# A change to a kernel

A Trainium2 kernel in Tile for eight cores. Each change is traced through the code before it is run; then its result is given, and at the end why.

## The inputs

From the reference program:

~~~python
kernel_name = 'mk_pixart_resid_d1_seqx_r4_7ef65d'
~~~

The reference program's inputs, by name, type and shape, before any split over the cores:

~~~text
x: bfloat16 [16, 128, 256]
ctx_1024: bfloat16 [16, 128, 256]
cond_1024: bfloat16 [16, 256]
L0_xcond_ln1_w: bfloat16 [256]
L0_xcond_ln1_b: bfloat16 [256]
L0_xcond_ln2_w: bfloat16 [256]
L0_xcond_ln2_b: bfloat16 [256]
L0_xcond_Wq: bfloat16 [1024, 256]
L0_xcond_Wkv: bfloat16 [2048, 256]
L0_xcond_Wo: bfloat16 [256, 1024]
L0_ffn_router_DE: bfloat16 [256, 8]
L0_ffn_w1_eDF: bfloat16 [8, 256, 704]
L0_ffn_w3_eDF: bfloat16 [8, 256, 704]
L0_ffn_w2_eFD: bfloat16 [8, 704, 256]
L0_ffn_ws1_DF: bfloat16 [256, 704]
L0_ffn_ws3_DF: bfloat16 [256, 704]
L0_ffn_ws2_FD: bfloat16 [704, 256]
~~~

## The kernel

This version passes the check below.

~~~python
import numpy as np
import ml_dtypes
import concourse.bass as bass
import concourse.tile as tile
from concourse import mybir
from concourse.libnrt import PhysicalAddress, get_dma_mask_from_physical, logical_to_physical_core_id
F32 = mybir.dt.float32
F16 = mybir.dt.float16
BF = mybir.dt.bfloat16
U32 = mybir.dt.uint32
I32 = mybir.dt.int32
ALU = mybir.AluOpType
ACT = mybir.ActivationFunctionType
AX = mybir.AxisListType
PSUM = bass.MemoryType.PSUM
ET = mybir.EngineType
B3 = ("core_a", "core_b", "hbm")
NF = 6
FT = 704 - 5 * 128
CAP = 64
def input_shard_spec():
    return {
        "x": (B3, None, None),
        "ctx_1024": (B3, None, None),
        "cond_1024": (B3, None),
    }
def kernel(tc: tile.TileContext, ins: dict, outs: list) -> None:
    nc = tc.nc
    x, ctx, cond = ins["x"], ins["ctx_1024"], ins["cond_1024"]
    out = outs[0]
    eye = np.eye(128, dtype=np.float32)
    ltri = np.triu(np.ones((128, 128), np.float32), 1)
    cb_np = np.concatenate([eye, ltri, np.ones((128, 128), np.float32), np.tile(np.arange(8) * CAP, (128, 1))], 1)
    cb_d = nc.inline_tensor(cb_np.astype(ml_dtypes.bfloat16), name="cb")
    cf_d = nc.inline_tensor(np.concatenate([eye, np.tile(np.arange(8, dtype=np.float32), (128, 1))], 1), name="cf")
    ci_d = nc.inline_tensor(np.tile(np.arange(8 * CAP), (128, 1)).astype(np.float16), name="ci")
    with (
        tc.tile_pool(name="w", bufs=1) as wp,
        tc.tile_pool(name="sb", bufs=2) as sb,
        tc.tile_pool(name="s3", bufs=4) as s3,
        tc.tile_pool(name="pb", bufs=4, space=PSUM) as pb,
    ):
        xin = wp.tile([128, 2, 256], BF, name="xin")
        cin = wp.tile([128, 2, 256], BF, name="cin")
        cb = wp.tile([128, 392], BF, name="cb_s")
        cf = wp.tile([128, 136], F32, name="cf_s")
        ci = wp.tile([128, 8 * CAP], F16, name="ci_s")
        pvr = wp.tile([6, 256], BF, name="pvr")
        wqT = wp.tile([128, 2, 1024], BF, name="wqT")
        wkvT = wp.tile([128, 2, 2048], BF, name="wkvT")
        wo = wp.tile([128, 2, 1024], BF, name="wo")
        rt = wp.tile([128, 2, 8], BF, name="rt")
        every = [wp.tile([128, 8, 256], BF, name=f"every{b}") for b in range(2)]
        res = [wp.tile([128, 256], BF, name=f"res{b}") for b in range(2)]
        nc.scalar.dma_start(out=xin[:], in_=x[:, :, :].rearrange("b p d -> p b d"))
        wq_d, wkv_d = ins["L0_xcond_Wq"], ins["L0_xcond_Wkv"]
        for d in range(2):
            nc.sync.dma_start_transpose(out=wqT[:, d, :], in_=wq_d[:, d * 128 : d * 128 + 128])
        nc.scalar.dma_start(out=cb[:], in_=cb_d[:, :])
        for i, n in enumerate(["ln2_w", "ln2_b", "ln1_w", "ln1_b"]):
            nc.gpsimd.dma_start(out=pvr[i : i + 1, :], in_=ins["L0_xcond_" + n][:].rearrange("(o d) -> o d", o=1))
        nc.scalar.dma_start(out=cin[:], in_=ctx[:, :, :].rearrange("b p d -> p b d"))
        nc.scalar.dma_start(out=pvr[4:6, :], in_=cond[:, :])
        for g in range(2):
            for d in range(2):
                nc.sync.dma_start_transpose(out=wkvT[:, d, g * 1024 : g * 1024 + 1024], in_=wkv_d[g * 1024 : g * 1024 + 1024, d * 128 : d * 128 + 128])
        nc.sync.dma_start(out=cf[:], in_=cf_d[:, :])
        nc.sync.dma_start(out=ci[:], in_=ci_d[:, :])
        nc.gpsimd.dma_start(out=rt[:], in_=ins["L0_ffn_router_DE"][:, :].rearrange("(t p) e -> p t e", p=128))
        nc.sync.dma_start(out=wo[:], in_=ins["L0_xcond_Wo"][:, :].rearrange("(t p) e -> p t e", p=128))
        identb, ltb, onesb, e64 = cb[:, 0:128], cb[:, 128:256], cb[:, 256:384], cb[:, 384:392]
        identf, iota8 = cf[:, 0:128], cf[:, 128:136]
        vv = nc.vector
        wu = wp.tile([128, 128], BF, name="wu")
        vv.memset(wu[:], 0.0)
        mhalf = wp.tile([128, 2], F32, name="mhalf")
        vv.memset(mhalf[:], -0.5)
        va = wp.tile([128, 4, 16, 65], BF, name="va")
        vv.memset(va[:, :, :, 64:65], 1.0)
        W1, W3, W2 = {}, {}, {}
        for e in [8, 0, 1, 2, 3, 4, 5, 6, 7]:
            w1 = wp.tile([128, 2, 768], BF, name=f"w1_{e}")
            w3 = wp.tile([128, 2, 768], BF, name=f"w3_{e}")
            w2 = wp.tile([128, NF, 256], BF, name=f"w2_{e}")
            if e < 8:
                s1, s3_, s2 = ins["L0_ffn_w1_eDF"][e], ins["L0_ffn_w3_eDF"][e], ins["L0_ffn_w2_eFD"][e]
            else:
                s1, s3_, s2 = ins["L0_ffn_ws1_DF"][:, :], ins["L0_ffn_ws3_DF"][:, :], ins["L0_ffn_ws2_FD"][:, :]
            vv.memset(w1[:, :, 704:768], 0.0)
            vv.memset(w3[:, :, 704:768], 0.0)
            vv.memset(w2[64:128, 5, :], 0.0)
            nc.sync.dma_start(out=w1[:, :, 0:704], in_=s1.rearrange("(t p) f -> p t f", p=128))
            nc.sync.dma_start(out=w3[:, :, 0:704], in_=s3_.rearrange("(t p) f -> p t f", p=128))
            nc.sync.dma_start(out=w2[:, 0:5, :], in_=s2[0:640, :].rearrange("(t p) d -> p t d", p=128))
            nc.sync.dma_start(out=w2[0:FT, 5, :], in_=s2[640:704, :])
            W1[e], W3[e], W2[e] = w1, w3, w2
        rtf = wp.tile([128, 2, 8], F32, name="rtf")
        lnf = wp.tile([128, 2, 6], F32, name="lnf")
        lsc = wp.tile([128, 2, 2], F32, name="lsc")
        lbi = wp.tile([128, 2, 2], F32, name="lbi")
        woT = wp.tile([128, 8, 256], BF, name="woT")
        kvT = [wp.tile([128, 2, 256], BF, name=f"kvT{b}") for b in range(2)]
        qT = [wp.tile([128, 8, 128], BF, name=f"qT{b}") for b in range(2)]
        kT = [wp.tile([128, 8, 256], BF, name=f"kT{b}") for b in range(2)]
        x2 = [wp.tile([128, 256], F32, name=f"x2_{b}") for b in range(2)]
        xn = [wp.tile([128, 256], BF, name=f"xn{b}") for b in range(2)]
        xnT = [wp.tile([128, 2, 128], BF, name=f"xnT{b}") for b in range(2)]
        mask = [wp.tile([128, 8], BF, name=f"mask{b}") for b in range(2)]
        Dg = [wp.tile([128, 8 * CAP], BF, name=f"Dg{b}") for b in range(2)]
        DT = [wp.tile([128, 4, 128], BF, name=f"DT{b}") for b in range(2)]
        on = [wp.tile([128, 16, 64], BF, name=f"on{b}") for b in range(2)]
        rcs = wp.tile([128, 32], F32, name="rcs")
        okc = wp.tile([128, 3], BF, name="okc")
        vcopy, acopy = vv.tensor_copy, nc.scalar.copy
        wue = wp.tile([128, 1], BF, name="wue")
        def transp(dst3, srcs, eng):
            p = pb.tile([128, 8, 128], BF, tag="pb", name="tp")
            for i, s in enumerate(srcs):
                nc.tensor.transpose(p[:, i, :], s, identb)
            eng(dst3, p[:, 0 : len(srcs), :])
        def rstd(mv, mul, add):
            t = s3.tile([128, 1], F32, name="rst")
            r = s3.tile([128, 1], F32, name="r")
            vv.tensor_scalar(t[:], mv[:, 1:2], mul, add, ALU.mult, ALU.add)
            nc.gpsimd.tensor_tensor(r[:], t[:], mhalf[:, 0:1], ALU.pow)
            return r
        def ln_stat(b, j):
            src = (cin, xin)[j]
            st = s3.tile([128, 6], F32, name="st")
            mv = s3.tile([128, 2], F32, name="mv")
            vv.bn_stats(st[:], src[:, b, :])
            vv.bn_aggr(mv[:], st[:])
            r = rstd(mv, *((1.0, 1e-5), (1.0 + 1e-5, 1e-10))[j])
            return b, j, src, mv, r
        def ln_norm(z):
            b, j, src, mv, r = z
            n = s3.tile([128, 256], BF, name="n")
            vv.tensor_scalar(n[:], src[:, b, :], mv[:, 0:1], r[:], ALU.subtract, ALU.mult)
            return b, j, n
        def ln_T(z, engs="va"):
            b, j, n = z
            p = pb.tile([128, 2, 128], BF, tag="pb", name="tpk")
            for d in range(2):
                nc.tensor.transpose(p[:, d, :], n[:, d * 128 : d * 128 + 128], identb)
            for d in range(2):
                sc = lnf[:, d, 2:3] if j == 0 else lsc[:, b, d : d + 1]
                bi = lnf[:, d, 3:4] if j == 0 else lbi[:, b, d : d + 1]
                dst = kvT[b][:, d, j * 128 : j * 128 + 128]
                if engs[d] == "v":
                    vv.tensor_scalar(dst, p[:, d, :], sc, bi, ALU.mult, ALU.add)
                else:
                    nc.scalar.activation(dst, p[:, d, :], ACT.Identity, bias=bi, scale=sc)
        def proj_q(b, u, eng):
            p = pb.tile([128, 4, 128], F32, tag="pb", name="pq")
            for i in range(4):
                t = u * 4 + i
                for d in range(2):
                    nc.tensor.matmul(p[:, i, :], wqT[:, d, t * 128 : t * 128 + 128], kvT[b][:, d, 128:256], start=d == 0, stop=d == 1)
            eng(qT[b][:, u * 4 : u * 4 + 4, :], p[:])
        def proj_k(b, u, eng):
            p = pb.tile([128, 2, 256], F32, tag="pb", name="pk")
            for i in range(2):
                t = u * 2 + i
                for d in range(2):
                    nc.tensor.matmul(p[:, i, :], wkvT[:, d, t * 128 : t * 128 + 128], kvT[b][:, d, :], start=d == 0, stop=d == 1)
            eng(kT[b][:, u * 2 : u * 2 + 2, :], p[:])
        def proj_v(b, j, g, eng):
            p = pb.tile([128, 512], F32, tag="pb", name="pv_")
            for d in range(2):
                nc.tensor.matmul(p[:], kvT[b][:, d, j * 128 : j * 128 + 128], wkvT[:, d, 1024 + g * 512 : 1536 + g * 512], start=d == 0, stop=d == 1)
            eng(va[:, b * 2 + j, g * 8 : g * 8 + 8, 0:64], p[:].rearrange("p (h f) -> p h f", f=64))
        pa_cm = tc.tile_pool(name="pa", bufs=2, space=PSUM)
        pa = pa_cm.__enter__()
        PTs = {}
        def S(b, g):
            ps = pa.tile([128, 2, 2, 2, 128], F32, tag="pa", name="ps")
            for i in range(2):
                t = g * 2 + i
                for kt in range(2):
                    for par in range(2):
                        rows = slice(par * 64, par * 64 + 64)
                        nc.tensor.matmul(ps[:, par, i, kt, :], kT[b][rows, t, kt * 128 : kt * 128 + 128], qT[b][rows, t, :], start=True, stop=True)
            PT = s3.tile([128, 2, 2, 2, 128], BF, tag="PT", name="PT")
            nc.scalar.activation(PT[:], ps[:], ACT.Exp, scale=0.125)
            PTs[b, g] = PT
        def AV(b, g):
            PT = PTs.pop((b, g))
            po = pb.tile([128, 4, 65], F32, tag="pb", name="po")
            for h in range(4):
                for kt in range(2):
                    nc.tensor.matmul(po[:, h, :], PT[:, h % 2, h // 2, kt, :], va[:, b * 2 + kt, g * 4 + h, :], start=kt == 0, stop=kt == 1)
            rc = rcs[:, b * 16 + g * 4 : b * 16 + g * 4 + 4].unsqueeze(2)
            vv.reciprocal(rc, po[:, :, 64:65])
            vv.tensor_tensor(on[b][:, g * 4 : g * 4 + 4, :], po[:, :, 0:64], rc.broadcast_to([128, 4, 64]), ALU.mult)
        ots = {}
        def on_T(b, half):
            if half == 0:
                ots[b] = sb.tile([128, 8, 128], BF, tag="ot", name="ot")
            onf = on[b][:].rearrange("p h f -> p (h f)")
            transp(ots[b][:, half * 4 : half * 4 + 4, :], [onf[:, t * 128 : t * 128 + 128] for t in range(half * 4, half * 4 + 4)], vcopy)
        xfs = {}
        def postA1(b):
            ot = ots[b]
            pw = pb.tile([128, 256], F32, tag="pb", name="pw")
            for t in range(8):
                nc.tensor.matmul(pw[:], ot[:, t, :], woT[:, t, :], start=t == 0, stop=t == 7)
            vv.tensor_tensor(x2[b][:], pw[:], xin[:, b, :], ALU.add)
            st = s3.tile([128, 6], F32, name="st")
            vv.bn_stats(st[:], x2[b][:])
            mv = s3.tile([128, 2], F32, name="mv")
            vv.bn_aggr(mv[:], st[:])
            xfs[b] = mv, rstd(mv, 1.0, 1e-5)
        def postA2(b):
            mv, r = xfs[b]
            xf = sb.tile([128, 256], F32, tag="xf", name="xf")
            vv.tensor_scalar(xf[:], x2[b][:], mv[:, 0:1], r[:, 0:1], ALU.subtract, ALU.mult)
            nc.gpsimd.tensor_copy(xn[b][:], xf[:])
            xfs[b] = xf
        xfTs = {}
        def postB(b):
            xf = xfs[b]
            xfT = sb.tile([128, 2, 128], F32, tag="xfT", name="xfT")
            p = pb.tile([128, 2, 128], F32, tag="pb", name="tpf")
            for d in range(2):
                nc.tensor.transpose(p[:, d, :], xf[:, d * 128 : d * 128 + 128], identf)
            vv.tensor_copy(xfT[:], p[:])
            nc.scalar.copy(xnT[b][:], p[:])
            xfTs[b] = xfT
        ixs, gts = {}, {}
        def postC(b):
            xfT = xfTs[b]
            pr = pb.tile([128, 8], F32, tag="pb", name="pr")
            for d in range(2):
                nc.tensor.matmul(pr[:], xfT[:, d, :], rtf[:, d, :], start=d == 0, stop=d == 1)
            m8 = sb.tile([128, 8], F32, name="m8")
            vv.max(m8[:], pr[:])
            ix = sb.tile([128, 8], U32, name="ix")
            vv.max_index(ix[:], m8[:], pr[:])
            ixf = sb.tile([128, 1], F32, name="ixf")
            vv.tensor_copy(ixf[:], ix[:, 0:1])
            vv.tensor_scalar(mask[b][:], iota8, ixf[:], None, ALU.is_equal)
            th = sb.tile([128, 1], F32, name="th")
            nc.scalar.activation(th[:], m8[:, 0:1], ACT.Tanh, scale=0.5)
            gt = sb.tile([128, 1], F32, name="gt")
            vv.tensor_scalar(gt[:], th[:], 0.5, 0.5, ALU.mult, ALU.add)
            ixs[b], gts[b] = ixf, gt
        def postD(b):
            pc = pb.tile([128, 8], F32, tag="pb", name="pc")
            nc.tensor.matmul(pc[:], onesb[0:1, :], e64[0:1, :], start=True, stop=False)
            if b == 1:
                nc.tensor.matmul(pc[:], onesb, mask[0][:], start=False, stop=False)
            nc.tensor.matmul(pc[:], ltb, mask[b][:], start=False, stop=True)
            junk = sb.tile([128, 8], F32, name="junk")
            slot = sb.tile([128, 1], F32, name="slot")
            vv.scalar_tensor_tensor(junk[:], pc[:], 1.0, mask[b][:], ALU.mult, ALU.mult, accum_out=slot[:])
            vv.tensor_scalar(Dg[b][:], ci[:], slot[:], gts[b][:], ALU.is_equal, ALU.mult)
            pos = sb.tile([128, 1], F32, name="pos")
            vv.scalar_tensor_tensor(pos[:], ixs[b][:], -float(CAP), slot[:], ALU.mult, ALU.add)
            vv.tensor_scalar(okc[:, 1 + b : 2 + b], pos[:], float(CAP), None, ALU.is_lt)
        def postE(b):
            p = pb.tile([128, 4, 128], BF, tag="pb", name="tpd")
            for q in range(4):
                nc.tensor.transpose(p[:, q, :], Dg[b][:, q * 128 : q * 128 + 128], identb)
            vv.tensor_scalar(DT[b][:], p[:], 0.0, None, ALU.is_gt)
        hss = [wp.tile([128, NF, 128], BF, name=f"hss{b}") for b in range(2)]
        def up(e, rhs, c0, k, n, dst):
            p1 = pc_.tile([128, 512], F32, tag="h", name="p1")
            p3 = pc_.tile([128, 512], F32, tag="h", name="p3")
            for p, W in ((p1, W1[e]), (p3, W3[e])):
                for c in range(c0, c0 + k):
                    for d in range(2):
                        nc.tensor.matmul(p[:, (c - c0) * n : (c - c0 + 1) * n], W[:, d, c * 128 : c * 128 + 128], rhs(d), start=d == 0, stop=d == 1)
            s = s3.tile([128, 512], BF, tag="s", name="s")
            nc.scalar.activation(s[:, 0 : k * n], p1[:, 0 : k * n], ACT.Silu)
            return lambda: vv.tensor_tensor(dst, s[:, 0 : k * n], p3[:, 0 : k * n], ALU.mult)
        def h_shared(b, c0, k):
            return up(8, lambda d: xnT[b][:, d, :], c0, k, 128, hss[b][:, c0 : c0 + k, :].rearrange("p c t -> p (c t)"))
        started = set()
        def w2_shared(b, c0=0, c1=NF):
            for c in range(c0, c1):
                nc.tensor.matmul(acc[b][:], hss[b][:, c, :], W2[8][:, c, :], start=b not in started, stop=False)
                started.add(b)
        hts = {}
        def h_exp(e):
            hts[e] = s3.tile([128, NF, CAP], BF, name="hTr")
            return up(e, lambda d: xgT[d][:, e * CAP : e * CAP + CAP], 0, NF, CAP, hts[e][:].rearrange("p c t -> p (c t)"))
        ops = {}
        def w2_exp(e):
            q, i = e // 2, e % 2
            if i == 0:
                ops[q] = pb.tile([128, 2, 128], F32, tag="pb", name="oT")
            for d in range(2):
                for c in range(NF):
                    nc.tensor.matmul(ops[q][:, d, i * CAP : i * CAP + CAP], W2[e][:, c, d * 128 : d * 128 + 128], hts[e][:, c, :], start=c == 0, stop=c == NF - 1)
        def oT_copy(q):
            oTs = sb.tile([128, 2, 128], BF, tag="oTs", name="oTs")
            vcopy(oTs[:], ops[q][:])
            ops[q] = oTs
        def scat(q):
            oTs = ops[q]
            p = pb.tile([128, 2, 128], BF, tag="pb", name="otp")
            for d in range(2):
                nc.tensor.transpose(p[:, d, :], oTs[:, d, :], identb)
            o = sb.tile([128, 256], BF, tag="o", name="o")
            vcopy(o[:], p[:].rearrange("p d t -> p (d t)"))
            ops[q] = o
        def scat2(q, bs=(0, 1)):
            for b in bs:
                nc.tensor.matmul(acc[b][:], DT[b][:, q, :], ops[q][:], start=b not in started, stop=q == 3)
                started.add(b)
        with tc.manual_schedule(engines={ET.PE, ET.Activation, ET.DVE, ET.Pool}):
            pwu = pb.tile([128, 128], F32, tag="pb", name="pwu")
            for i in range(42):
                nc.tensor.matmul(pwu[:], wu[:], wu[:], start=True, stop=True)
            nc.scalar.activation(wue[:], pwu[:, 0:1], ACT.Exp)
            zx0 = ln_stat(0, 1)
            zc0 = ln_stat(0, 0)
            nx0 = ln_norm(zx0)
            pvp = pb.tile([128, 2, 6], BF, tag="pb", name="pvp")
            for d in range(2):
                nc.tensor.transpose(pvp[:, d, :], pvr[:, d * 128 : d * 128 + 128], identb[0:6, 0:6])
            vcopy(lnf[:], pvp[:])
            vv.scalar_tensor_tensor(lsc[:, 0, :], lnf[:, :, 4], 1.0, lnf[:, :, 0], ALU.add, ALU.mult)
            vv.scalar_tensor_tensor(lbi[:, 0, :], lnf[:, :, 4], 1.0, lnf[:, :, 1], ALU.add, ALU.mult)
            vv.scalar_tensor_tensor(lsc[:, 1, :], lnf[:, :, 5], 1.0, lnf[:, :, 0], ALU.add, ALU.mult)
            vv.scalar_tensor_tensor(lbi[:, 1, :], lnf[:, :, 5], 1.0, lnf[:, :, 1], ALU.add, ALU.mult)
            vv.tensor_add(lbi[:, 0, :], lbi[:, 0, :], lnf[:, :, 4])
            vv.tensor_add(lbi[:, 1, :], lbi[:, 1, :], lnf[:, :, 5])
            ln_T(nx0)
            nc0 = ln_norm(zc0)
            ln_T(nc0)
            zx1 = ln_stat(1, 1)
            proj_q(0, 0, acopy)
            zc1 = ln_stat(1, 0)
            proj_k(0, 0, vcopy)
            proj_k(0, 1, vcopy)
            proj_q(0, 1, acopy)
            nx1 = ln_norm(zx1)
            S(0, 0)
            proj_k(0, 2, vcopy)
            ln_T(nx1, "vv")
            nc1 = ln_norm(zc1)
            S(0, 1)
            proj_k(0, 3, vcopy)
            ln_T(nc1, "vv")
            proj_v(0, 0, 0, acopy)
            S(0, 2)
            proj_v(0, 1, 0, vcopy)
            proj_v(0, 0, 1, acopy)
            S(0, 3)
            AV(0, 0)
            proj_v(0, 1, 1, vcopy)
            proj_q(1, 0, acopy)
            AV(0, 1)
            proj_k(1, 0, vcopy)
            AV(0, 2)
            transp(woT[:, :, 0:128], [wo[:, 0, t * 128 : t * 128 + 128] for t in range(8)], acopy)
            on_T(0, 0)
            AV(0, 3)
            proj_k(1, 1, vcopy)
            proj_q(1, 1, acopy)
            S(1, 0)
            transp(woT[:, :, 128:256], [wo[:, 1, t * 128 : t * 128 + 128] for t in range(8)], vcopy)
            vcopy(rtf[:], rt[:])
            on_T(0, 1)
            proj_k(1, 2, acopy)
            S(1, 1)
            proj_k(1, 3, vcopy)
            postA1(0)
            proj_v(1, 0, 0, acopy)
            S(1, 2)
            proj_v(1, 1, 0, vcopy)
            AV(1, 0)
            S(1, 3)
            proj_v(1, 0, 1, acopy)
            postA2(0)
            AV(1, 1)
            proj_v(1, 1, 1, vcopy)
            postB(0)
            AV(1, 2)
            on_T(1, 0)
            postC(0)
            AV(1, 3)
            postD(0)
            pa_cm.__exit__(None, None, None)
            pc_cm = tc.tile_pool(name="pc", bufs=4, space=PSUM)
            pc_ = pc_cm.__enter__()
            m1 = h_shared(0, 0, 4)
            postE(0)
            on_T(1, 1)
            m1()
            postA1(1)
            acc = [pb.tile([128, 256], F32, tag="pb", name=f"acc{b}") for b in range(2)]
            m = h_shared(0, 4, 2)
            xgT = [wp.tile([128, 8 * CAP], BF, name=f"xgT{d}") for d in range(2)]
            pg = [pc_.tile([128, 512], F32, tag="h", name=f"pg{d}") for d in range(2)]
            def gather(b):
                for d in range(2):
                    nc.tensor.matmul(pg[d][:], xn[b][:, d * 128 : d * 128 + 128], Dg[b][:], start=b == 0, stop=b == 1)
            m()
            postA2(1)
            w2_shared(0)
            postB(1)
            gather(0)
            postC(1)
            m1 = h_shared(1, 0, 4)
            postD(1)
            gather(1)
            for c0, c1 in ((0, 128), (128, 512)):
                vcopy(xgT[0][:, c0:c1], pg[0][:, c0:c1])
                acopy(xgT[1][:, c0:c1], pg[1][:, c0:c1])
            postE(1)
            m1()
            m = h_shared(1, 4, 2)
            m()
            gd = sb.tile([128, 32], F32, name="gd")
            gcnt = sb.tile([128, 1], F32, name="gcnt")
            vv.tensor_scalar(gd[:], rcs[:], 1e-25, None, ALU.is_ge)
            gj = sb.tile([128, 32], F32, name="gj")
            vv.scalar_tensor_tensor(gj[:], rcs[:], 1e25, gd[:], ALU.is_le, ALU.mult, accum_out=gcnt[:])
            vcopy(okc[:, 0:1], gcnt[:])
            pk_ = pb.tile([128, 3], F32, tag="pb", name="pk_")
            nc.tensor.matmul(pk_[:], onesb, okc[:], start=True, stop=True)
            tot = sb.tile([128, 1], F32, name="tot")
            vv.tensor_reduce(tot[:], pk_[:], axis=AX.X, op=ALU.add)
            bad = wp.tile([128, 1], I32, name="bad")
            vv.tensor_scalar(bad[:], tot[:], 4352.0, None, ALU.not_equal)
            for q in range(4):
                a, b = 2 * q, 2 * q + 1
                m = h_exp(a)
                if q > 1:
                    scat2(q - 2)
                if q:
                    w2_exp(a - 1)
                m()
                if q:
                    oT_copy(q - 1)
                m = h_exp(b)
                w2_exp(a)
                m()
                if q:
                    scat(q - 1)
            scat2(2)
            w2_shared(1, 0, 3)
            w2_exp(7)
            oT_copy(3)
            w2_shared(1, 3, 6)
            scat(3)
            scat2(3)
            for b in range(2):
                nc.gpsimd.memset(every[b][:], 0.0)
            for b in range(2):
                vv.tensor_tensor(res[b][:], acc[b][:], x2[b][:], ALU.add)
        bv = nc.values_load(bad[0:1, 0:1], min_val=0, max_val=1, skip_runtime_bounds_check_because="is_not_equal writes 0 or 1")
        with tc.If(bv, preferred_fallthrough_block=False):
            fallback(tc, sb, s3, pc_, pb, xin, qT, kT, va, woT, rtf, iota8, identb, identf, mhalf, W1, W3, W2, x2, xn, xnT, on, res)
        pc_cm.__exit__(None, None, None)
        with tc.collective(replica_groups=[list(range(8))], shared_outs=[every[0][:], every[1][:]], sems=2) as cc:
            for arm in tc.SwitchCoreId([ET.Pool], n=128):
                rank = arm.logical % 8
                root = logical_to_physical_core_id(arm.logical - rank, arm.node_id_4)
                pa_ = PhysicalAddress.from_phys(root, node_id=arm.node_id_4)
                if rank:
                    for b in range(2):
                        cc.remote_dma(
                            every[b][:, rank, :], res[b][:], remote_sem=cc.sems[b], pid=pa_.pnc, routing_id=pa_.rid,
                            dma_engine_mask=get_dma_mask_from_physical(int(arm), root),
                        )
                else:
                    n = 0
                    for r in range(1, 8):
                        src = logical_to_physical_core_id(arm.logical + r, arm.node_id_4)
                        n += bin(get_dma_mask_from_physical(src, root)).count("1")
                    cc.wait_entry_barrier(synchronizes=[every[0][:], every[1][:]])
                    for b in range(2):
                        cc.wait_inc(cc.sems[b], n, acquire=[every[b][:]])
        dst = out[:, :, :].rearrange("(r b) p d -> p r b d", b=2)
        for b in range(2):
            nc.scalar.dma_start(out=dst[:, 0, b, :], in_=res[b][:])
        nc.sync.dma_start(out=dst[:, 1:8, 0, :], in_=every[0][:, 1:8, :])
        nc.scalar.dma_start(out=dst[:, 1:8, 1, :], in_=every[1][:, 1:8, :])
def fallback(tc, sb, s3, pc_, pb, xin, qT, kT, va, woT, rtf, iota8, identb, identf, mhalf, W1, W3, W2, x2, xn, xnT, on, res):
    nc = tc.nc
    vv = nc.vector
    gm = [sb.tile([128, 8], F32, name=f"f_gm{b}") for b in range(2)]
    for b in range(2):
        for g in range(4):
            ps = [pc_.tile([128, 2, 256], F32, tag="h", name=f"f_ps{par}") for par in range(2)]
            for i in range(2):
                for par in range(2):
                    t = g * 2 + i
                    rows = slice(par * 64, par * 64 + 64)
                    nc.tensor.matmul(ps[par][:, i, :], qT[b][rows, t, :], kT[b][rows, t, :], start=True, stop=True)
            nm = sb.tile([128, 2, 2], F32, name="f_nm")
            for par in range(2):
                vv.tensor_reduce(nm[:, par, :], ps[par][:], axis=AX.X, op=ALU.max)
            nm2 = sb.tile([128, 2, 2], F32, name="f_nm2")
            vv.tensor_scalar(nm2[:], nm[:], -0.125, None, ALU.mult)
            P = s3.tile([128, 4, 256], BF, tag="PT", name="f_P")
            for i in range(2):
                for par in range(2):
                    nc.scalar.activation(P[:, i * 2 + par, :], ps[par][:, i, :], ACT.Exp, bias=nm2[:, par, i : i + 1], scale=0.125)
            pt = pb.tile([128, 8, 128], BF, tag="pb", name="f_pt")
            for h in range(4):
                for kt in range(2):
                    nc.tensor.transpose(pt[:, h * 2 + kt, :], P[:, h, kt * 128 : kt * 128 + 128], identb)
            PT = s3.tile([128, 8, 128], BF, tag="PT", name="f_PT")
            vv.tensor_copy(PT[:], pt[:])
            po = pb.tile([128, 4, 65], F32, tag="pb", name="f_po")
            for h in range(4):
                for kt in range(2):
                    nc.tensor.matmul(po[:, h, :], PT[:, h * 2 + kt, :], va[:, b * 2 + kt, g * 4 + h, :], start=kt == 0, stop=kt == 1)
            rc = sb.tile([128, 4, 1], F32, name="f_rc")
            vv.reciprocal(rc[:], po[:, :, 64:65])
            vv.tensor_tensor(on[b][:, g * 4 : g * 4 + 4, :], po[:, :, 0:64], rc[:].broadcast_to([128, 4, 64]), ALU.mult)
        onf = on[b][:].rearrange("p h f -> p (h f)")
        p = pb.tile([128, 8, 128], BF, tag="pb", name="f_tp")
        for t in range(8):
            nc.tensor.transpose(p[:, t, :], onf[:, t * 128 : t * 128 + 128], identb)
        ot = sb.tile([128, 8, 128], BF, tag="ot", name="f_ot")
        vv.tensor_copy(ot[:], p[:])
        pw = pb.tile([128, 256], F32, tag="pb", name="f_pw")
        for t in range(8):
            nc.tensor.matmul(pw[:], ot[:, t, :], woT[:, t, :], start=t == 0, stop=t == 7)
        vv.tensor_tensor(x2[b][:], pw[:], xin[:, b, :], ALU.add)
        st = sb.tile([128, 6], F32, name="f_st")
        vv.bn_stats(st[:], x2[b][:])
        mv = sb.tile([128, 2], F32, name="f_mv")
        vv.bn_aggr(mv[:], st[:])
        t_ = sb.tile([128, 1], F32, name="f_t")
        r = sb.tile([128, 1], F32, name="f_r")
        vv.tensor_scalar(t_[:], mv[:, 1:2], 1e-5, None, ALU.add)
        nc.gpsimd.tensor_tensor(r[:], t_[:], mhalf[:, 0:1], ALU.pow)
        xf = sb.tile([128, 256], F32, tag="xf", name="f_xf")
        vv.tensor_scalar(xf[:], x2[b][:], mv[:, 0:1], r[:], ALU.subtract, ALU.mult)
        vv.tensor_copy(xn[b][:], xf[:])
        p = pb.tile([128, 2, 128], F32, tag="pb", name="f_tpf")
        for d in range(2):
            nc.tensor.transpose(p[:, d, :], xf[:, d * 128 : d * 128 + 128], identf)
        xfT = sb.tile([128, 2, 128], F32, tag="xfT", name="f_xfT")
        vv.tensor_copy(xfT[:], p[:])
        vv.tensor_copy(xnT[b][:], p[:])
        pr = pb.tile([128, 8], F32, tag="pb", name="f_pr")
        for d in range(2):
            nc.tensor.matmul(pr[:], xfT[:, d, :], rtf[:, d, :], start=d == 0, stop=d == 1)
        m8 = sb.tile([128, 8], F32, name="f_m8")
        vv.max(m8[:], pr[:])
        ix = sb.tile([128, 8], U32, name="f_ix")
        vv.max_index(ix[:], m8[:], pr[:])
        ixf = sb.tile([128, 1], F32, name="f_ixf")
        vv.tensor_copy(ixf[:], ix[:, 0:1])
        th = sb.tile([128, 1], F32, name="f_th")
        nc.scalar.activation(th[:], m8[:, 0:1], ACT.Tanh, scale=0.5)
        gt = sb.tile([128, 1], F32, name="f_gt")
        vv.tensor_scalar(gt[:], th[:], 0.5, 0.5, ALU.mult, ALU.add)
        vv.tensor_scalar(gm[b][:], iota8, ixf[:], gt[:], ALU.is_equal, ALU.mult)
    for e in [8] + list(range(8)):
        for b in range(2):
            if e == 8:
                xg = xnT[b]
            else:
                g_ = sb.tile([128, 256], BF, tag="o", name="f_g")
                vv.tensor_scalar(g_[:], xn[b][:], gm[b][:, e : e + 1], None, ALU.mult)
                p = pb.tile([128, 2, 128], BF, tag="pb", name="f_tpg")
                for d in range(2):
                    nc.tensor.transpose(p[:, d, :], g_[:, d * 128 : d * 128 + 128], identb)
                xg = sb.tile([128, 2, 128], BF, tag="oTs", name="f_xg")
                vv.tensor_copy(xg[:], p[:])
            hT = sb.tile([128, NF, 128], BF, tag="hTs", name="f_hT")
            for c0, k in ((0, 4), (4, 2)):
                ph = [pc_.tile([128, 512], F32, tag="h", name=f"f_ph{j}") for j in range(2)]
                for j, W in ((0, W1[e]), (1, W3[e])):
                    for c in range(c0, c0 + k):
                        for d in range(2):
                            nc.tensor.matmul(ph[j][:, (c - c0) * 128 : (c - c0 + 1) * 128], W[:, d, c * 128 : c * 128 + 128], xg[:, d, :], start=d == 0, stop=d == 1)
                s = s3.tile([128, 512], BF, tag="s", name="f_s")
                nc.scalar.activation(s[:, 0 : k * 128], ph[0][:, 0 : k * 128], ACT.Silu)
                vv.tensor_tensor(hT[:, c0 : c0 + k, :].rearrange("p c t -> p (c t)"), s[:, 0 : k * 128], ph[1][:, 0 : k * 128], ALU.mult)
            pf = pb.tile([128, 256], F32, tag="pb", name="f_pf")
            for c in range(NF):
                nc.tensor.matmul(pf[:], hT[:, c, :], W2[e][:, c, :], start=c == 0, stop=c == NF - 1)
            vv.tensor_add(x2[b][:], x2[b][:], pf[:])
    for b in range(2):
        vv.tensor_copy(res[b][:], x2[b][:])
~~~

## The check

Each version is built for the chip and then run in the instruction-level simulator with its race detector on. The run must end, and the outputs must be finite and agree with the reference within bounds. A version can fail by a data race, a semaphore race, a deadlock, NaN or inf, wrong values, a read of memory that it has not written, or a refusal by the build. The simulator fills memory that was never written with NaN and refuses most reads of bytes that still belong to an earlier tile. Tile gives a tile its slot at its first write; tiles of one tag take their slots in the order in which the code first writes them, while other ready work may be reordered; a deadlock over slots is found when the kernel is built.

## Change 1, to the kernel above

~~~diff
--- before.py
+++ after.py
@@ -52,15 +52,15 @@
         rt = wp.tile([128, 2, 8], BF, name="rt")
         every = [wp.tile([128, 8, 256], BF, name=f"every{b}") for b in range(2)]
         res = [wp.tile([128, 256], BF, name=f"res{b}") for b in range(2)]
-        nc.scalar.dma_start(out=xin[:], in_=x[:, :, :].rearrange("b p d -> p b d"))
+        nc.sync.dma_start(out=xin[:], in_=x[:, :, :].rearrange("b p d -> p b d"))
+        nc.scalar.dma_start(out=cb[:], in_=cb_d[:, :])
+        nc.sync.dma_start(out=cin[:], in_=ctx[:, :, :].rearrange("b p d -> p b d"))
+        nc.scalar.dma_start(out=pvr[4:6, :], in_=cond[:, :])
+        for i, n in enumerate(["ln2_w", "ln2_b", "ln1_w", "ln1_b"]):
+            nc.gpsimd.dma_start(out=pvr[i : i + 1, :], in_=ins["L0_xcond_" + n][:].rearrange("(o d) -> o d", o=1))
         wq_d, wkv_d = ins["L0_xcond_Wq"], ins["L0_xcond_Wkv"]
         for d in range(2):
             nc.sync.dma_start_transpose(out=wqT[:, d, :], in_=wq_d[:, d * 128 : d * 128 + 128])
-        nc.scalar.dma_start(out=cb[:], in_=cb_d[:, :])
-        for i, n in enumerate(["ln2_w", "ln2_b", "ln1_w", "ln1_b"]):
-            nc.gpsimd.dma_start(out=pvr[i : i + 1, :], in_=ins["L0_xcond_" + n][:].rearrange("(o d) -> o d", o=1))
-        nc.scalar.dma_start(out=cin[:], in_=ctx[:, :, :].rearrange("b p d -> p b d"))
-        nc.scalar.dma_start(out=pvr[4:6, :], in_=cond[:, :])
         for g in range(2):
             for d in range(2):
                 nc.sync.dma_start_transpose(out=wkvT[:, d, g * 1024 : g * 1024 + 1024], in_=wkv_d[g * 1024 : g * 1024 + 1024, d * 128 : d * 128 + 128])
@@ -110,7 +110,7 @@
         DT = [wp.tile([128, 4, 128], BF, name=f"DT{b}") for b in range(2)]
         on = [wp.tile([128, 16, 64], BF, name=f"on{b}") for b in range(2)]
         rcs = wp.tile([128, 32], F32, name="rcs")
-        okc = wp.tile([128, 3], BF, name="okc")
+        rtc = wp.tile([128, 2, 8], F32, name="rtc")
         vcopy, acopy = vv.tensor_copy, nc.scalar.copy
         wue = wp.tile([128, 1], BF, name="wue")
         def transp(dst3, srcs, eng):
@@ -118,24 +118,23 @@
             for i, s in enumerate(srcs):
                 nc.tensor.transpose(p[:, i, :], s, identb)
             eng(dst3, p[:, 0 : len(srcs), :])
-        def rstd(mv, mul, add):
-            t = s3.tile([128, 1], F32, name="rst")
-            r = s3.tile([128, 1], F32, name="r")
-            vv.tensor_scalar(t[:], mv[:, 1:2], mul, add, ALU.mult, ALU.add)
-            nc.gpsimd.tensor_tensor(r[:], t[:], mhalf[:, 0:1], ALU.pow)
-            return r
-        def ln_stat(b, j):
-            src = (cin, xin)[j]
-            st = s3.tile([128, 6], F32, name="st")
-            mv = s3.tile([128, 2], F32, name="mv")
-            vv.bn_stats(st[:], src[:, b, :])
-            vv.bn_aggr(mv[:], st[:])
-            r = rstd(mv, *((1.0, 1e-5), (1.0 + 1e-5, 1e-10))[j])
-            return b, j, src, mv, r
-        def ln_norm(z):
-            b, j, src, mv, r = z
+        def ln_stat(b):
+            mv = s3.tile([128, 2, 2], F32, name="mv")
+            t = s3.tile([128, 2], F32, name="rst")
+            r = s3.tile([128, 2], F32, name="r")
+            sts = [s3.tile([128, 6], F32, name=f"st{j}") for j in range(2)]
+            for j, src in ((1, xin), (0, cin)):
+                vv.bn_stats(sts[j][:], src[:, b, :])
+            for j in (1, 0):
+                vv.bn_aggr(mv[:, j, :], sts[j][:])
+            for j, (mul, add) in ((1, (1.0 + 1e-5, 1e-10)), (0, (1.0, 1e-5))):
+                vv.tensor_scalar(t[:, j : j + 1], mv[:, j, 1:2], mul, add, ALU.mult, ALU.add)
+            nc.gpsimd.tensor_tensor(r[:], t[:], mhalf[:], ALU.pow)
+            return mv, r
+        def ln_norm(b, j, z):
+            mv, r = z
             n = s3.tile([128, 256], BF, name="n")
-            vv.tensor_scalar(n[:], src[:, b, :], mv[:, 0:1], r[:], ALU.subtract, ALU.mult)
+            vv.tensor_scalar(n[:], (cin, xin)[j][:, b, :], mv[:, j, 0:1], r[:, j : j + 1], ALU.subtract, ALU.mult)
             return b, j, n
         def ln_T(z, engs="va"):
             b, j, n = z
@@ -198,52 +197,53 @@
                 ots[b] = sb.tile([128, 8, 128], BF, tag="ot", name="ot")
             onf = on[b][:].rearrange("p h f -> p (h f)")
             transp(ots[b][:, half * 4 : half * 4 + 4, :], [onf[:, t * 128 : t * 128 + 128] for t in range(half * 4, half * 4 + 4)], vcopy)
-        xfs = {}
-        def postA1(b):
+        mvs, rs, rhs_ = {}, {}, {}
+        def postA(b):
             ot = ots[b]
             pw = pb.tile([128, 256], F32, tag="pb", name="pw")
             for t in range(8):
                 nc.tensor.matmul(pw[:], ot[:, t, :], woT[:, t, :], start=t == 0, stop=t == 7)
             vv.tensor_tensor(x2[b][:], pw[:], xin[:, b, :], ALU.add)
-            st = s3.tile([128, 6], F32, name="st")
+        def postStat(b):
+            st = s3.tile([128, 6], F32, name="st0")
             vv.bn_stats(st[:], x2[b][:])
-            mv = s3.tile([128, 2], F32, name="mv")
+            mv = s3.tile([128, 2], F32, name="mv2")
             vv.bn_aggr(mv[:], st[:])
-            xfs[b] = mv, rstd(mv, 1.0, 1e-5)
-        def postA2(b):
-            mv, r = xfs[b]
-            xf = sb.tile([128, 256], F32, tag="xf", name="xf")
-            vv.tensor_scalar(xf[:], x2[b][:], mv[:, 0:1], r[:, 0:1], ALU.subtract, ALU.mult)
-            nc.gpsimd.tensor_copy(xn[b][:], xf[:])
-            xfs[b] = xf
+            r = s3.tile([128, 2], F32, name="r")
+            nc.gpsimd.tensor_scalar(r[:, 0:1], mv[:, 1:2], 1e-5, -0.5, ALU.add, ALU.pow)
+            nc.gpsimd.tensor_scalar(r[:, 1:2], r[:, 0:1], 0.5, None, ALU.mult)
+            mvs[b], rs[b] = mv, r
+        def postN(b):
+            vv.tensor_scalar(xn[b][:], x2[b][:], mvs[b][:, 0:1], rs[b][:, 0:1], ALU.subtract, ALU.mult)
+        def postNT(b):
+            p = pb.tile([128, 2, 128], BF, tag="pb", name="tpn")
+            for d in range(2):
+                nc.tensor.transpose(p[:, d, :], xn[b][:, d * 128 : d * 128 + 128], identb)
+            nc.scalar.copy(xnT[b][:], p[:])
         xfTs = {}
         def postB(b):
-            xf = xfs[b]
             xfT = sb.tile([128, 2, 128], F32, tag="xfT", name="xfT")
             p = pb.tile([128, 2, 128], F32, tag="pb", name="tpf")
             for d in range(2):
-                nc.tensor.transpose(p[:, d, :], xf[:, d * 128 : d * 128 + 128], identf)
+                nc.tensor.transpose(p[:, d, :], x2[b][:, d * 128 : d * 128 + 128], identf)
             vv.tensor_copy(xfT[:], p[:])
-            nc.scalar.copy(xnT[b][:], p[:])
             xfTs[b] = xfT
-        ixs, gts = {}, {}
+        prs, m8s, gts = {}, {}, {}
         def postC(b):
             xfT = xfTs[b]
             pr = pb.tile([128, 8], F32, tag="pb", name="pr")
             for d in range(2):
-                nc.tensor.matmul(pr[:], xfT[:, d, :], rtf[:, d, :], start=d == 0, stop=d == 1)
+                nc.tensor.matmul(pr[:], xfT[:, d, :], rtc[:, d, :], start=d == 0, stop=d == 1)
             m8 = sb.tile([128, 8], F32, name="m8")
             vv.max(m8[:], pr[:])
-            ix = sb.tile([128, 8], U32, name="ix")
-            vv.max_index(ix[:], m8[:], pr[:])
-            ixf = sb.tile([128, 1], F32, name="ixf")
-            vv.tensor_copy(ixf[:], ix[:, 0:1])
-            vv.tensor_scalar(mask[b][:], iota8, ixf[:], None, ALU.is_equal)
+            vv.tensor_scalar(mask[b][:], pr[:], m8[:, 0:1], None, ALU.is_equal)
+            m8s[b] = m8
+        def postG(b):
             th = sb.tile([128, 1], F32, name="th")
-            nc.scalar.activation(th[:], m8[:, 0:1], ACT.Tanh, scale=0.5)
+            nc.scalar.activation(th[:], m8s[b][:, 0:1], ACT.Tanh, scale=rs[b][:, 1:2])
             gt = sb.tile([128, 1], F32, name="gt")
             vv.tensor_scalar(gt[:], th[:], 0.5, 0.5, ALU.mult, ALU.add)
-            ixs[b], gts[b] = ixf, gt
+            gts[b] = gt
         def postD(b):
             pc = pb.tile([128, 8], F32, tag="pb", name="pc")
             nc.tensor.matmul(pc[:], onesb[0:1, :], e64[0:1, :], start=True, stop=False)
@@ -254,9 +254,6 @@
             slot = sb.tile([128, 1], F32, name="slot")
             vv.scalar_tensor_tensor(junk[:], pc[:], 1.0, mask[b][:], ALU.mult, ALU.mult, accum_out=slot[:])
             vv.tensor_scalar(Dg[b][:], ci[:], slot[:], gts[b][:], ALU.is_equal, ALU.mult)
-            pos = sb.tile([128, 1], F32, name="pos")
-            vv.scalar_tensor_tensor(pos[:], ixs[b][:], -float(CAP), slot[:], ALU.mult, ALU.add)
-            vv.tensor_scalar(okc[:, 1 + b : 2 + b], pos[:], float(CAP), None, ALU.is_lt)
         def postE(b):
             p = pb.tile([128, 4, 128], BF, tag="pb", name="tpd")
             for q in range(4):
@@ -313,37 +310,34 @@
             for i in range(42):
                 nc.tensor.matmul(pwu[:], wu[:], wu[:], start=True, stop=True)
             nc.scalar.activation(wue[:], pwu[:, 0:1], ACT.Exp)
-            zx0 = ln_stat(0, 1)
-            zc0 = ln_stat(0, 0)
-            nx0 = ln_norm(zx0)
+            z0 = ln_stat(0)
             pvp = pb.tile([128, 2, 6], BF, tag="pb", name="pvp")
             for d in range(2):
                 nc.tensor.transpose(pvp[:, d, :], pvr[:, d * 128 : d * 128 + 128], identb[0:6, 0:6])
-            vcopy(lnf[:], pvp[:])
-            vv.scalar_tensor_tensor(lsc[:, 0, :], lnf[:, :, 4], 1.0, lnf[:, :, 0], ALU.add, ALU.mult)
-            vv.scalar_tensor_tensor(lbi[:, 0, :], lnf[:, :, 4], 1.0, lnf[:, :, 1], ALU.add, ALU.mult)
-            vv.scalar_tensor_tensor(lsc[:, 1, :], lnf[:, :, 5], 1.0, lnf[:, :, 0], ALU.add, ALU.mult)
-            vv.scalar_tensor_tensor(lbi[:, 1, :], lnf[:, :, 5], 1.0, lnf[:, :, 1], ALU.add, ALU.mult)
-            vv.tensor_add(lbi[:, 0, :], lbi[:, 0, :], lnf[:, :, 4])
-            vv.tensor_add(lbi[:, 1, :], lbi[:, 1, :], lnf[:, :, 5])
+            acopy(lnf[:], pvp[:])
+            nx0 = ln_norm(0, 1, z0)
+            nc0 = ln_norm(0, 0, z0)
+            for b in range(2):
+                vv.scalar_tensor_tensor(lsc[:, b, :], lnf[:, :, 4 + b], 1.0, lnf[:, :, 0], ALU.add, ALU.mult)
+                vv.scalar_tensor_tensor(lbi[:, b, :], lnf[:, :, 4 + b], 1.0, lnf[:, :, 1], ALU.add, ALU.mult)
+            for b in range(2):
+                vv.tensor_add(lbi[:, b, :], lbi[:, b, :], lnf[:, :, 4 + b])
             ln_T(nx0)
-            nc0 = ln_norm(zc0)
             ln_T(nc0)
-            zx1 = ln_stat(1, 1)
             proj_q(0, 0, acopy)
-            zc1 = ln_stat(1, 0)
             proj_k(0, 0, vcopy)
+            z1 = ln_stat(1)
             proj_k(0, 1, vcopy)
             proj_q(0, 1, acopy)
-            nx1 = ln_norm(zx1)
             S(0, 0)
+            nx1 = ln_norm(1, 1, z1)
             proj_k(0, 2, vcopy)
-            ln_T(nx1, "vv")
-            nc1 = ln_norm(zc1)
+            nc1 = ln_norm(1, 0, z1)
             S(0, 1)
             proj_k(0, 3, vcopy)
+            ln_T(nx1, "vv")
+            proj_v(0, 0, 0, acopy)
             ln_T(nc1, "vv")
-            proj_v(0, 0, 0, acopy)
             S(0, 2)
             proj_v(0, 1, 0, vcopy)
             proj_v(0, 0, 1, acopy)
@@ -357,74 +351,98 @@
             transp(woT[:, :, 0:128], [wo[:, 0, t * 128 : t * 128 + 128] for t in range(8)], acopy)
             on_T(0, 0)
             AV(0, 3)
+            transp(woT[:, :, 128:256], [wo[:, 1, t * 128 : t * 128 + 128] for t in range(8)], vcopy)
+            proj_q(1, 1, acopy)
             proj_k(1, 1, vcopy)
-            proj_q(1, 1, acopy)
+            on_T(0, 1)
             S(1, 0)
-            transp(woT[:, :, 128:256], [wo[:, 1, t * 128 : t * 128 + 128] for t in range(8)], vcopy)
+            prt = pb.tile([128, 8], F32, tag="pb", name="prt")
+            for d in range(2):
+                nc.tensor.matmul(prt[:], onesb, rt[:, d, :], start=d == 0, stop=d == 1)
+            proj_k(1, 2, acopy)
+            postA(0)
+            S(1, 1)
             vcopy(rtf[:], rt[:])
-            on_T(0, 1)
-            proj_k(1, 2, acopy)
-            S(1, 1)
+            for d in range(2):
+                vv.scalar_tensor_tensor(rtc[:, d, :], prt[:], -1.0 / 256, rtf[:, d, :], ALU.mult, ALU.add)
+            postStat(0)
             proj_k(1, 3, vcopy)
-            postA1(0)
             proj_v(1, 0, 0, acopy)
+            postN(0)
             S(1, 2)
             proj_v(1, 1, 0, vcopy)
+            proj_v(1, 0, 1, acopy)
+            S(1, 3)
+            postB(0)
             AV(1, 0)
-            S(1, 3)
-            proj_v(1, 0, 1, acopy)
-            postA2(0)
+            proj_v(1, 1, 1, vcopy)
+            postC(0)
+            postNT(0)
             AV(1, 1)
-            proj_v(1, 1, 1, vcopy)
-            postB(0)
+            postG(0)
+            on_T(1, 0)
             AV(1, 2)
-            on_T(1, 0)
-            postC(0)
+            postD(0)
             AV(1, 3)
-            postD(0)
             pa_cm.__exit__(None, None, None)
             pc_cm = tc.tile_pool(name="pc", bufs=4, space=PSUM)
             pc_ = pc_cm.__enter__()
             m1 = h_shared(0, 0, 4)
+            on_T(1, 1)
             postE(0)
-            on_T(1, 1)
             m1()
-            postA1(1)
+            postA(1)
             acc = [pb.tile([128, 256], F32, tag="pb", name=f"acc{b}") for b in range(2)]
             m = h_shared(0, 4, 2)
             xgT = [wp.tile([128, 8 * CAP], BF, name=f"xgT{d}") for d in range(2)]
-            pg = [pc_.tile([128, 512], F32, tag="h", name=f"pg{d}") for d in range(2)]
             def gather(b):
                 for d in range(2):
                     nc.tensor.matmul(pg[d][:], xn[b][:, d * 128 : d * 128 + 128], Dg[b][:], start=b == 0, stop=b == 1)
+            postB(1)
             m()
-            postA2(1)
-            w2_shared(0)
-            postB(1)
+            postStat(1)
+            pg = [pc_.tile([128, 512], F32, tag="h", name=f"pg{d}") for d in range(2)]
             gather(0)
             postC(1)
-            m1 = h_shared(1, 0, 4)
+            w2_shared(0, 0, 3)
+            postN(1)
+            postG(1)
             postD(1)
+            postNT(1)
+            w2_shared(0, 3, 6)
             gather(1)
             for c0, c1 in ((0, 128), (128, 512)):
                 vcopy(xgT[0][:, c0:c1], pg[0][:, c0:c1])
                 acopy(xgT[1][:, c0:c1], pg[1][:, c0:c1])
+            m1 = h_shared(1, 0, 4)
             postE(1)
             m1()
+            gd = sb.tile([128, 32], F32, name="gd")
+            gcnt = sb.tile([128, 1], F32, name="gcnt")
+            gj = sb.tile([128, 32], F32, name="gj")
+            gcb = sb.tile([128, 1], BF, name="gcb")
+            c9 = sb.tile([128, 9], F32, name="c9")
+            tot = sb.tile([128, 1], F32, name="tot")
+            n8 = sb.tile([128, 1], F32, name="n8")
+            bad = wp.tile([128, 1], I32, name="bad")
+            def guard1():
+                vv.tensor_scalar(gd[:], rcs[:], 1e-25, None, ALU.is_ge)
+                vv.scalar_tensor_tensor(gj[:], rcs[:], 1e25, gd[:], ALU.is_le, ALU.mult, accum_out=gcnt[:])
+                vcopy(gcb[:], gcnt[:])
+            def guard2():
+                pk_ = pb.tile([128, 9], F32, tag="pb", name="pk_")
+                for b in range(2):
+                    nc.tensor.matmul(pk_[:, 0:8], onesb, mask[b][:], start=b == 0, stop=b == 1)
+                nc.tensor.matmul(pk_[:, 8:9], onesb, gcb[:], start=True, stop=True)
+                vcopy(c9[:], pk_[:])
+            def guard3():
+                vv.tensor_reduce(tot[:], c9[:], axis=AX.X, op=ALU.add)
+                vv.tensor_scalar(c9[:, 0:8], c9[:, 0:8], float(CAP), None, ALU.is_le)
+                vv.tensor_reduce(n8[:], c9[:, 0:8], axis=AX.X, op=ALU.add)
+                vv.scalar_tensor_tensor(tot[:], n8[:], 65536.0, tot[:], ALU.mult, ALU.add)
+                vv.tensor_scalar(bad[:], tot[:], 8 * 65536.0 + 4352.0, None, ALU.not_equal)
             m = h_shared(1, 4, 2)
             m()
-            gd = sb.tile([128, 32], F32, name="gd")
-            gcnt = sb.tile([128, 1], F32, name="gcnt")
-            vv.tensor_scalar(gd[:], rcs[:], 1e-25, None, ALU.is_ge)
-            gj = sb.tile([128, 32], F32, name="gj")
-            vv.scalar_tensor_tensor(gj[:], rcs[:], 1e25, gd[:], ALU.is_le, ALU.mult, accum_out=gcnt[:])
-            vcopy(okc[:, 0:1], gcnt[:])
-            pk_ = pb.tile([128, 3], F32, tag="pb", name="pk_")
-            nc.tensor.matmul(pk_[:], onesb, okc[:], start=True, stop=True)
-            tot = sb.tile([128, 1], F32, name="tot")
-            vv.tensor_reduce(tot[:], pk_[:], axis=AX.X, op=ALU.add)
-            bad = wp.tile([128, 1], I32, name="bad")
-            vv.tensor_scalar(bad[:], tot[:], 4352.0, None, ALU.not_equal)
             for q in range(4):
                 a, b = 2 * q, 2 * q + 1
                 m = h_exp(a)
@@ -440,8 +458,14 @@
                 m()
                 if q:
                     scat(q - 1)
+                else:
+                    guard1()
+                if q == 1:
+                    guard2()
+                if q == 2:
+                    guard3()
+            w2_shared(1, 0, 3)
             scat2(2)
-            w2_shared(1, 0, 3)
             w2_exp(7)
             oT_copy(3)
             w2_shared(1, 3, 6)
~~~

### Trace

**Step 1, the hunks.**
- DMA order: `xin` and `cin` move to the sync queue. `cb` and the `pvr` rows are issued earlier.
- `okc` goes. `rtc` [128,2,8] F32 arrives.
- `ln_stat(b)` handles both sources, with tags `mv`, `rst`, `r`, `st0`, `st1`. `ln_norm` takes b, j, z.
- `postA1/postA2` become `postA`, `postStat`, `postN`, `postNT`. Pool gets two `tensor_scalar` calls.
- `postB` transposes `x2`. `postC` uses `rtc` and compares `pr` with its maximum. `postG` scales the Tanh by `rs[b][:, 1:2]`.
- `postD` loses `pos` and `okc`.
- Call order changes from `ln_stat` to the end. `prt` is a new tile of tag "pb". `pg` is made later.
- The guard becomes `guard1/2/3`, with `c9`, `n8`, `gcb` and a nine-column `pk_`.
- `w2_shared(1, 0, 3)` and `scat2(2)` swap.

**Step 2, DMA.** The four gpsimd loads write `pvr` rows 0..3 and the scalar load writes rows 4:6, so the rows are disjoint. The transposing loads all still come from sync, so there is one transposing stream and no second one to corrupt it. Consumers are tile accesses and get their own waits.

**Step 3, `ln_stat`.** Is `r` read where `t` was not written? The loop writes t[:,1:2] and t[:,0:1], then Pool reads both columns and `mhalf[:]`, which is [128,2] and fully memset. The constants are (1+1e-5, 1e-10) for j=1 and (1.0, 1e-5) for j=0, as before.

Tag counts against bufs=4:
- `r`: two from `ln_stat` and two from `postStat`, 4 in all, each [128,2].
- `st0`: also 4. `n`: 4.

Nothing is recycled in any of these.

**Step 4, modulation.** `lnf` is now written by ACT from PSUM, a BF read into an F32 write, both legal. With b=0 and b=1, `lnf[:, :, 4 + b]` gives columns 4 and 5, and the two adds follow their products. `ln_T(nx0)` reads `lsc`/`lbi` after that. The values match the old lines.

**Step 5, router algebra.** Is the argmax still that of the normalised row? `prt` = ones^T·rt[:,0] + ones^T·rt[:,1], which is the sum over all 256 rows on every partition. `rtc = prt * (-1/256) + rtf`. Then x2·rtc = x2·rt − mean·colsum = (x2 − mean)·rt. The old logit is that times r > 0, so the order is kept. The gate is tanh(0.5·r·m8), and `r[:, 1:2]` holds 0.5·r. It agrees, up to fp32 rounding. `rtf` is copied just before `rtc`, and `rtc` precedes `postC(0)`.

**Step 6, operands.** The `rtc` instruction has one PSUM input (`prt`) and one SBUF input. The mask instruction reads `pr` from PSUM with a [P,1] SBUF scalar. Both Pool calls touch SBUF only. The second reads column 0, which the first wrote on the same partitions, hence on the same Q7 core, and the tile dependency covers it as well. ALU.pow already runs on Pool through `tensor_tensor`. The Trainium skill does not say that the scalar form differs. The transpose of `x2` is F32 with `identf` into F32.

**Step 7, mask and ties.** `m8[:, 0:1]` is the maximum of the same `pr` words, so the equality holds in at least one column. A tie sets two ones and raises the counts, which the guard must notice (step 11).

**Step 8, order of producers.**
- S(1,0) reads t=0,1: `proj_k(1,0)`, `proj_q(1,0)`.
- S(1,1) reads t=2,3: `proj_k(1,1)`.
- S(1,2) reads t=4,5: `proj_k(1,2)`, `proj_q(1,1)`.
- S(1,3) reads t=6,7: `proj_k(1,3)`.

All are earlier in the code. AV(1,0) and AV(1,1) use heads 0..7, from `proj_v(1,0,0)` and `(1,1,0)`. AV(1,2) uses heads 8..11, and both g=1 projections come before it. `on_T(1,0)` reads heads 0..7 after AV(1,1). `on_T(1,1)` follows AV(1,3). `on_T(0,1)` follows AV(0,3). `proj_v(0,0,0)` ahead of `ln_T(nc1)` reads only `kvT[0]`.

**Step 9, PT slots.** S(1,3) now precedes AV(1,0). Can it starve? Live PT tiles are S(1,0) to S(1,3), four with bufs=4. The fourth takes the slot of S(0,3), whose AV(0,3) is earlier on PE. The same number was live at S(0,3), before AV(0,0). No cycle arises.

**Step 10, PSUM slots.** Banks are pb 4 and pa 2×2 (4096 B each), 8 in all. Later pc takes the place of pa with 4.

`prt` is held over `pk(1,2)` and `pw`, 3 live. DVE reads it before `proj_k(1,3)` in code order, so the fourth tile needs nothing later.

For "h": two tiles of `h_shared(0,0,4)` and two of `(0,4,2)`. `pg` takes the pair freed by `m1()`. `h_shared(1,0,4)` takes the pair freed by `m()`, which is before `gather(0)`.

`acc[0]` is first written at `w2_shared(0,0,3)`, with c=0 starting. `w2_shared(0,3,6)` sees b in `started`. Its bank is its own, so other `first_mm` matmuls do not clear its bits. `pg` groups stay open from `gather(0)` to `gather(1)`, each in its own bank.

At q=1: acc0, oT(1), otp(0), pk_. That is four, with oT(0) copied by `oT_copy(0)`. At q=2 `scat2(0)` first writes `acc[1]`. otp(0) and pk_ have both been evacuated by earlier DVE lines, so a slot is free.

**Step 11, guard.** Does the second start in `pk_` damage columns 0:8? Their group is already stopped, and PSUM's zero region clears bits, not data (the Trainium skill's PSUM page). Column 8 then overwrites itself. `vcopy(c9[:], pk_[:])` reads nine written columns.

In normal use the counts sum to 256 and the `gcb` total is 32·128 = 4096, so `tot` = 4352. `n8` = 8, giving 8·65536+4352 = 528640, exact in fp32. `gcnt` ≤ 32 is exact in BF.

A count of 64 gives slots e·64+0..63, inside the expert's range, and `is_le` CAP agrees with that. Before, `pos < 64` meant the same.

`guard3` sums `c9` before overwriting it. `guard1` runs at q=0, `guard2` at q=1, `guard3` at q=2. `bad` is therefore written before `values_load`. A tie makes the total differ from 4352 when all denominators are in range, so the fallback runs.

**Step 12, the rest of block 1.** The order is `postB(1)`, `postStat(1)`, `postC(1)`, `postN(1)`, `postG(1)`, `postD(1)`, `postNT(1)`, then `gather(1)` and `h_shared(1,0,4)`. `xn[1]`, `Dg[1]`, `xnT[1]`, `rs[1]` and `gts[1]` are all produced before their reads. For block 0, `postNT(0)` and `postG(0)` precede `h_shared(0,0,4)` and `postD(0)`. `scat2(2)` still precedes `scat2(3)`, which carries the stop.

**Step 13, fallback.** It recomputes from `rtf`, `iota8` and `identf`, all still written. Tag "xf" now belongs only to `f_xf`. `okc` and `ixs` have no remaining reader.

**Step 14, forecast.** No fault was found. The riskiest new access is the router on un-normalised `x2`. It is closed by `vv.scalar_tensor_tensor(rtc[:, d, :], prt[:], -1.0 / 256, rtf[:, d, :], ...)`, which removes the mean exactly as an algebraic identity. What remains is a near-tie flipped by rounding, and the Pool scalar pow. The version should pass.

Verdict before the run: it passes the check (chance of passing: 88 in 100).

### Result

The version was refused by the build.

~~~text
AssertionError: tensor_scalar on nc.gpsimd: op0=add and op1=pow must each be one of bypass, add, subtract, mult, max, min, is_equal, is_gt, is_ge, is_le, is_lt, the Pool engine's TENSOR_SCALAR op set (neuron-cc: NCC_IXCG966 "Instruction engine check failed (Pool)"; a bit-vector op pair is a Vector-engine-only form there, NCC_IBIR766). not_equal and the bit-vector ops run on nc.vector.tensor_scalar; divide, pow, mod and abs_max on neither engine's tensor_scalar
~~~

## Trying a fix

The message rejects a Pool `tensor_scalar` with op0=add and op1=pow: pow is missing from the listed Pool set and is barred from both engines' `tensor_scalar`. The only printed call with that pair is `nc.gpsimd.tensor_scalar(r[:, 0:1], mv[:, 1:2], 1e-5, -0.5, ALU.add, ALU.pow)` in `postStat`, which change 1 put in place of the two-part `rstd`. Step 6 inferred support from the `tensor_tensor` pow, a different instruction form. A repair has to supply (variance + 1e-5)^-0.5 with allowed forms. The add can stay a Pool `tensor_scalar`; pow goes through `nc.gpsimd.tensor_tensor` with `mhalf`, as in `ln_stat` and `fallback`. Moving the pair to Vector would meet the same refusal. The next Pool `tensor_scalar` uses only mult, which is listed; no other printed `tensor_scalar` has pow.

~~~diff
--- before.py
+++ after.py
@@ -211,5 +211,7 @@
             vv.bn_aggr(mv[:], st[:])
             r = s3.tile([128, 2], F32, name="r")
-            nc.gpsimd.tensor_scalar(r[:, 0:1], mv[:, 1:2], 1e-5, -0.5, ALU.add, ALU.pow)
+            t = s3.tile([128, 2], F32, name="rst")
+            nc.gpsimd.tensor_scalar(t[:, 0:1], mv[:, 1:2], 1e-5, None, ALU.add)
+            nc.gpsimd.tensor_tensor(r[:, 0:1], t[:, 0:1], mhalf[:, 0:1], ALU.pow)
             nc.gpsimd.tensor_scalar(r[:, 1:2], r[:, 0:1], 0.5, None, ALU.mult)
             mvs[b], rs[b] = mv, r
~~~

The add is in the printed Pool set and the pow takes the form that `ln_stat` already uses. `mhalf` holds -0.5 in both columns. Tag `rst` gains two tiles of the same shape, four in all for bufs=4, and only the written column of `t` is read. The refusal came while the kernel was being built, so a later fault in the reordered slots or a near-tie in the router could still show; the counts argue against the former. Chance of passing: 87 in 100.

The patched version passed the check.

The run confirms that the three-line form builds and agrees with the reference; it was not run on a chip. The patch cures the fault for the check: the refused form is gone and the value is the same. It gives up the fusion of add and power in one Pool instruction and adds a small tile. The add could equally have gone to Vector, as in `ln_stat`. The run did not test the `rst` slot count alone.

## Why change 1 failed

Legality on Pool belongs to the pair of instruction form and op, not to the op alone. The rule comes from the build's own assertion, which checks both ops of a Pool `tensor_scalar` against that instruction's set. Before the change, `rstd` protected these lines: Vector did the multiply and add, and Pool took the power through `tensor_tensor`, with its exponent read from a tile.

On a chip. The build refuses this version, so no program exists and nothing reaches a chip.

The trace in hindsight. The forecast was wrong at step 6, which took legality in one instruction form as legality in another and closed on the absence of a rule. The printed code gave a warning: `fallback` adds epsilon with `vv.tensor_scalar(t_[:], mv[:, 1:2], 1e-5, None, ALU.add)`, whose second op is unused, yet takes the power with `nc.gpsimd.tensor_tensor` and the `mhalf` tile of -0.5, which serves no other purpose. `rstd` and the new `ln_stat`, whose `tensor_scalar` uses both ops, also take the power through `mhalf`. The new line was the only pow in a scalar form. That is a strong hint and not a proof; the rule itself is known from the message. Step 14 did name the Pool scalar pow as a remaining doubt but gave it little weight. The patched version passed, which bears out the router algebra of step 5 and the slot counts of steps 9 and 10 as far as the check reaches.

To carry over. When a change folds an op such as pow from `tensor_tensor` into a `tensor_scalar` on Pool, check each op against that instruction's own op set on that engine, and treat a constant tile kept solely to avoid the scalar form as a sign that the form may be refused.
